# A change to a kernel

A Trainium2 kernel in raw Bass. Each change is traced through the code before it is run; then its result is given, and at the end why.

## The inputs

The reference program's inputs, by name, type and shape:

~~~text
x: float32 [32, 56, 128]
ctx_768: float32 [32, 1500, 96]
g_xattn: float32 [4]
g_ffn: float32 [4]
L0_xattn_Wq: float32 [128, 128]
L0_xattn_bq: float32 [128]
L0_xattn_Wk: float32 [96, 128]
L0_xattn_bk: float32 [128]
L0_xattn_Wv: float32 [96, 128]
L0_xattn_bv: float32 [128]
L0_xattn_Wo: float32 [128, 128]
L0_xattn_bo: float32 [128]
L0_xattn_ln_gamma: float32 [128]
L0_xattn_ln_beta: float32 [128]
L0_ffn_gate_w: float32 [128, 64]
L0_ffn_gate_b: float32 [64]
L0_ffn_w1: float32 [64, 128, 512]
L0_ffn_b1: float32 [64, 512]
L0_ffn_w2: float32 [64, 512, 128]
L0_ffn_b2: float32 [64, 128]
L1_xattn_Wq: float32 [128, 1024]
L1_xattn_Wk: float32 [96, 1024]
L1_xattn_Wv: float32 [96, 1024]
L1_xattn_Wo: float32 [1024, 128]
L1_xattn_bo: float32 [128]
L1_ffn_router_w: float32 [128, 16]
L1_ffn_wg_r: float32 [16, 128, 32]
L1_ffn_wu_r: float32 [16, 128, 32]
L1_ffn_wd_r: float32 [16, 32, 128]
L1_ffn_wg_s: float32 [2, 128, 64]
L1_ffn_wu_s: float32 [2, 128, 64]
L1_ffn_wd_s: float32 [2, 64, 128]
L2_xattn_W_d2v: float32 [128, 96]
L2_xattn_b_d2v: float32 [128]
L2_xattn_W_img: float32 [128, 128]
L2_xattn_b_img: float32 [128]
L2_xattn_W_txt: float32 [128, 128]
L2_xattn_b_txt: float32 [128]
L2_xattn_W_att0: float32 [64, 128]
L2_xattn_b_att0: float32 [64]
L2_xattn_W_att1: float32 [64, 128]
L2_xattn_b_att1: float32 [64]
L2_xattn_W_f1: float32 [512, 256]
L2_xattn_b_f1: float32 [512]
L2_xattn_W_f2: float32 [128, 512]
L2_xattn_b_f2: float32 [128]
L2_ffn_gate_w: float32 [128, 8]
L2_ffn_sw_gate: float32 [128, 128]
L2_ffn_sw_up: float32 [128, 128]
L2_ffn_sw_down: float32 [128, 128]
L2_ffn_ew_gate: float32 [8, 128, 128]
L2_ffn_ew_up: float32 [8, 128, 128]
L2_ffn_ew_down: float32 [8, 128, 128]
L3_xattn_Wq: float32 [128, 128]
L3_xattn_bq: float32 [128]
L3_xattn_Wk: float32 [96, 128]
L3_xattn_bk: float32 [128]
L3_xattn_Wv: float32 [96, 128]
L3_xattn_bv: float32 [128]
L3_xattn_Wo: float32 [128, 128]
L3_xattn_bo: float32 [128]
L3_ffn_w1: float32 [512, 128]
L3_ffn_b1: float32 [512]
L3_ffn_w2: float32 [128, 512]
L3_ffn_b2: float32 [128]
~~~

## The kernel

This version passes the check below. Parts that the changes do not touch are left out, as marked.

~~~python
from contextlib import ExitStack
import numpy as np
import concourse.bass as bass
from concourse import mybir
F32 = mybir.dt.float32
F32R = mybir.dt.float32r
BF16 = mybir.dt.bfloat16
I16 = mybir.dt.int16
I32 = mybir.dt.int32
U32 = mybir.dt.uint32
ALU = mybir.AluOpType
ACT = mybir.ActivationFunctionType
AX = mybir.AxisListType
B, NQ, D = 32, 56, 128
NK, DC = 1500, 96
# ... lines 16 to 19 left out
NT = T // TT
H = 16
# ... lines 22 to 26 left out
KA = DC + 1
KM = DC + 2
LN_EPS = 1e-5
MAGIC = 1.5 * 2.0 ** 23
# ... lines 31 to 33 left out
        self.sem = nc.alloc_semaphore(name)
        self.base = 0
    def at(self, n):
        return self.base + n
class Core:
    def __init__(self, nc, ctx, d, out):
        self.nc, self.ctx, self.d, self.out = nc, ctx, d, out
        self.ps = ctx.enter_context(nc.psum_tensor("ps", [128, 8, 512], F32))
        self.xT = self.sb("xT", [D, T])
        self.xn = self.sb("xn", [D, T])
# ... lines 44 to 53 left out
    def sb(self, name, shape, dt=F32, ctx=None):
        return (ctx or self.ctx).enter_context(self.nc.sbuf_tensor(name, shape, dt))
    def sig(self, name):
        s = Signal(self.nc, f"{name}_{self.part}")
        self.signals.append(s)
        return s
# ... lines 60 to 64 left out
                def _(pool):
                    nc.clear_and_free_semaphores([s.sem for s in old])
# ... lines 67 to 78 left out
    def linker(self, eng, which):
        s = self.step[which]
        def link(ins):
            ins.then_inc(s.sem, 1)
            s.base += 1
            eng.wait_ge(s.sem, s.base)
        return link
# ... lines 86 to 89 left out
def v(core, name, p=128):
    n = VECS.index(name)
    return core.vec[0:p, n:n + 1]
# ... lines 93 to 98 left out
        def _(sp):
            sp.dma_start(core.xT[:, :], d["xT"]).then_inc(loaded.sem, 16)
            sp.dma_start(core.vec[:, :], d["vec"]).then_inc(loaded.sem, 16)
            sp.dma_start(g_in[:, :], d["gates"]).then_inc(loaded.sem, 16)
            sp.wait_ge(loaded.sem, 48)
        @block.scalar
        def _(act):
            act.wait_ge(loaded.sem, 48)
            nc.scalar.activation(core.tg[:, :], g_in[:, :], ACT.Tanh).then_inc(consts.sem, 1)
        @block.vector
        def _(dve):
            nc.vector.memset(core.J[:, :], 1.0 / D).then_inc(consts.sem, 1)
            nc.vector.memset(core.ones[:, :], 1.0).then_inc(consts.sem, 1)
            nc.vector.memset(core.eps[:, :], LN_EPS).then_inc(consts.sem, 1)
# ... lines 113 to 127 left out
def layer_norm(core, src, dst, tag, finish=None, loads=None):
    nc, ps = core.nc, core.ps
    mean, cen, sq, var, std, inv, spread = (core.mean_ready, core.centred, core.squared, core.var_ready,
                                            core.std_ready, core.inverse_ready, core.inverse_spread)
# ... lines 132 to 142 left out
                def _(sp):
                    loads(sp)
# ... lines 145 to 159 left out
            def _(act):
                for c in range(NCH):
                    act.wait_ge(cen.sem, cen.at(c + 1))
                    nc.scalar.activation(x2[:, columns(c)], xc[:, columns(c)], ACT.Square).then_inc(sq.sem, 1)
                act.wait_ge(var.sem, var.at(1))
                nc.scalar.activation(sd[:, :], ps[:, 4, 0:CH], ACT.Sqrt, bias=core.eps[:, :]).then_inc(std.sem, 1)
# ... lines 166 to 186 left out
        def _(dve):
            link = core.linker(dve, "dve")
            link(nc.vector.scalar_tensor_tensor(out=core.xT[:, :], in0=src[:, :],
                                                scalar=core.tg[:, gate:gate + 1], in1=core.xT[:, :],
                                                op0=ALU.mult, op1=ALU.add))
CS = 4
# ... lines 193 to 203 left out
        projected, squared, reduced, maxed, summed, ones_row = (core.sig(f"cs_{n}") for n in (
            "projected", "squared", "reduced", "maxed", "summed", "ones_row"))
# ... lines 206 to 217 left out
            def _(pool):
                nc.gpsimd.memset(ct[DC:KA, :, :], 1.0).then_inc(ones_row.sem, 1)
# ... lines 220 to 279 left out
            def _(sp):
                sp.dma_start(wq[:, :], d["L0_Wq"]).then_inc(w_in.sem, 16)
# ... lines 282 to 316 left out
HB = B // 2
NP = HB // 2
QV = H // 4 * NQ
def fold_weights(core, L, M, N, cq, scale, keep_max, dh, values):
    nc, d, ps = core.nc, core.d, core.ps
# ... lines 322 to 340 left out
            def _(sp):
                for dst, name in loads:
                    sp.dma_start(dst, d[f"{L}_{name}"]).then_inc(w_in.sem, 16)
                sp.wait_ge(w_in.sem, nw)
# ... lines 345 to 378 left out
    nc, ps = core.nc, core.ps
# ... lines 380 to 383 left out
        def _(pe):
            with pe.Fori(0, nch) as c:
                for h in range(H):
                    w = qa if h % 2 == 0 else qd_
                    pe.wait_ge(w.sem, w.at(8 * c + h // 2 + 1))
                    nc.tensor.matmul(ps[0:KA, h % 8, 0:CH], M[:, h, :],
                                     src[:, bass.ds(c * CH + half * nch * CH, CH)],
                                     start=True, stop=True).then_inc(qmm.sem, 1)
# ... lines 392 to 438 left out
def attention_normed(core, L, qn, bo, rk, bit, image):
    nc, d, ps = core.nc, core.d, core.ps
    S = {n: core.sig(f"{L}_{n}").sem for n in NORMED_SIGNALS}
    VALUE_STEPS, IMAGE_STEPS, PAIR_STEP = (1, 2, 3, 4), (5, 7, 9), 5
    with ExitStack() as ctx:
        def sb(n, shape, dt=F32):
            return core.sb(f"{L}_{n}", shape, dt, ctx)
# ... lines 446 to 455 left out
        IR, IQ = sb("img_r", [DC, 500]), sb("img_q", [DC, 500], BF16)
        IO = [sb(f"img_o{c}", [128, 500], I16) for c in range(3)]
        SB = [ps[:, 0:2, 0:HALF], ps[:, 2:4, 0:HALF]]
        first = Batch(None, 0)
# ... lines 460 to 495 left out
        with nc.Block() as block:
# ... lines 497 to 503 left out
                def store_image(b):
                    for c in range(3):
                        sp.wait_ge(S["img_seen"], b.lin(3, c + 1))
                        sp.dma_start(image.first[bass.ds(b.lin(1, 0), 1), :, columns(c)]
                                     .rearrange("o p n -> (o p) n"), IO[c][:, :]).then_inc(S[f"img_out{c}"], 16)
# ... lines 509 to 593 left out
                    nc.tensor.matmul(image_bank(c), bit.q["d2v"][:, 0, :], IQ[:, :],
                                     start=True, stop=True).then_inc(S["img_made"], 1)
# ... lines 596 to 741 left out
            def _(dve):
# ... lines 743 to 756 left out
                def round_image(b, c):
# ... lines 758 to 768 left out
                def see_image(b, c):
# ... lines 770 to 834 left out
WIDE = {"raw_in0": 16 * NP, "raw_in1": 16 * NP, "hi_in0": 16 * NP, "hi_in1": 16 * NP,
        "keys_split0": 3 * NP, "keys_split1": 3 * NP, "rows_in0": 16 * NP, "rows_in1": 16 * NP,
        "qb_ready0": NP, "qb_ready1": NP, "ctr_in0": 16 * NP, "ctr_in1": 16 * NP,
        "chunk_scored": 24 * NP, "chunk_maxed": 24 * NP, "max_ready": 2 * NP,
# ... lines 839 to 846 stand in the diff
    cq = core.sb(f"{L}_cq", [KA, H], F32, outer)
    S = {n: core.sig(f"{L}_{n}") for n in [*WIDE, "ones_set"]}
    with outer:
        fold_weights(core, L, M, N, cq, scale, True, 64, None)
        for half in range(2):
# ... lines 852 to 859 stand in the diff
        return S[name].sem, S[name].at(n)
    def sb(name, shape, dt=F32):
        return core.sb(f"{tag}_{name}", shape, dt, ctx)
# ... lines 863 to 874 left out
    mu = sb("mu", [TT, 8])
# ... lines 876 to 881 stand in the diff
    def two(ap):
# ... lines 883 to 887 left out
    def batch(ap, i, s):
        return ap[bass.ds(2 * i + s + b0, 1), :, :].rearrange("o p n -> (o p) n")
    def negated(i, s):
# ... lines 891 to 896 stand in the diff
            body(i, True, True, True)
        for i in range(NP - last, NP):
            body(i, True, i + 1 < NP, i + 2 < NP)
    with nc.Block() as block:
# ... lines 901 to 956 left out
                                        ).then_inc(S["u_normed"].sem, 1)
# ... lines 958 to 985 left out
        def _(pe):
            def chunks(i, s, k, ahead=False):
# ... lines 988 to 990 left out
                if not ahead:
                    pe.wait_ge(*at("chunk_maxed", 24 * i + 12 * s + k))
                elif 12 * s + k >= 2:
                    pe.wait_ge(*at("chunk_maxed", 12 * s + k - 1))
# ... lines 995 to 1000 left out
            def project(i):
                pe.wait_ge(*at("u_normed", 2 * i + 3))
# ... lines 1003 to 1006 left out
                mm.then_inc(S["projected"].sem, 1)
# ... lines 1008 to 1021 left out
            def weigh(i, n):
# ... lines 1023 to 1026 left out
                pe.wait_ge(*at("exped", 24 * i + n + 3))
                for a in range(2):
# ... lines 1029 to 1034 stand in the diff
                        pe.wait_ge(*at("chunk_maxed", 24 * i + 24 + k + 1))
                    project(i - 1)
            def body(i, prev, nxt, after):
                for k in range(24):
# ... lines 1039 to 1048 stand in the diff
                        score(i + 1, k - 22)
                    if k % KT == 0:
                        aside(i, k, prev, nxt)
                        weigh(i, k)
            pe.wait_ge(S["ones_set"].sem, 2 * half + 2)
            for k in range(24):
                chunks(0, k // 12, k % 12, True)
            pe.wait_ge(*at("chunk_maxed", 24))
# ... lines 1057 to 1059 left out
            pe.wait_ge(*at("u_normed", 2 * NP))
            project(NP - 1)
        @block.scalar
        def _(act):
            act.sem_inc(S["exped"].sem, 2)
            act.sem_inc(S["u_copied"].sem, 1)
            def out(i):
                act.wait_ge(*at("projected", i + 1))
                nc.scalar.activation(core.OT[:, bass.ds((2 * i + b0) * NQ, 2 * NQ)], ps[:, 6, 0:2 * NQ],
                                     ACT.Identity, bias=bo).then_inc(S["out_copied"].sem, 1)
            def copy_sums(i, s):
# ... lines 1071 to 1078 stand in the diff
                        copy_sums(i - 1, 1)
                    if n == 13:
# ... lines 1081 to 1083 left out
                    nc.scalar.activation(two(P[:, n % 2, :]), SB[n % 2], ACT.Exp
                                         ).then_inc(S["exped"].sem, 1)
            pairs(act, body)
            copy_sums(NP - 1, 1)
            out(NP - 1)
        @block.vector
        def _(dve):
            dve.sem_inc(S["weighed"].sem, 2)
            dve.sem_inc(S["u_normed"].sem, 1)
            def chunk_max(i, s, k, ahead=False):
                bank = 0 if ahead and k % 2 == 1 else 6
                dve.wait_ge(*at("chunk_scored", 24 * i + 12 * s + k + 1))
                nc.vector.tensor_reduce(mp[:, 2 * k:2 * k + 2], ps[0:TT, bank:bank + 2, 0:500],
                                        AX.X, ALU.max).then_inc(S["chunk_maxed"].sem, 1)
                if k < 11:
                    return
                dve.wait_ge(*at("chunk_maxed", 24 * i + 12 * s + 12))
# ... lines 1101 to 1103 left out
                nc.vector.tensor_scalar(negated(i, s), mu[:, :], -1.0, None, ALU.mult
                                        ).then_inc(S["max_negated"].sem, 1)
# ... lines 1106 to 1111 stand in the diff
                        chunk_max(i + 1, k // 12, k % 12)
                    if k == 3 and prev:
# ... lines 1114 to 1121 stand in the diff
        S[name].base += n
class Batch:
# ... lines 1124 to 1145 left out
def attention_clipped(core, L, src, bo, scale, clip, csum):
    nc, d, ps = core.nc, core.d, core.ps
    S = {n: core.sig(f"{L}_{n}").sem for n in CLIP_SIGNALS}
    outer = ExitStack()
    ok = core.sb(f"{L}_ok", [128, 2 * QV], F32, outer)
    with outer:
        with ExitStack() as ctx:
            clipped_pass(core, L, S, src, bo, scale, clip, ok, ctx)
        N = core.sb(f"{L}_N", [KA, H, D], F32, outer)
        fold_values(core, L, N)
        uniform_if_nan(core, L, N, ok, csum, bo, outer)
def fold_values(core, L, N):
    nc, d, ps = core.nc, core.d, core.ps
    w_in, made, copied = (core.sig(f"{L}_{n}") for n in ("n_w_in", "n_made", "n_copied"))
    with ExitStack() as c2:
        wva = core.sb(f"{L}_wva", [DH, H, KA], F32, c2)
        wo = core.sb(f"{L}_wo", [DH, H, D], F32, c2)
        with nc.Block() as block:
            @block.sync
            def _(sp):
                for dst, name in ((wva, "WvA"), (wo, "Wo")):
                    sp.dma_start(dst[:, :, :], d[f"{L}_{name}"]).then_inc(w_in.sem, 16)
                sp.wait_ge(w_in.sem, 32)
            @block.tensor
            def _(pe):
                pe.wait_ge(w_in.sem, 32)
                for h in range(H):
                    mm = nc.tensor.matmul(ps[0:KA, 4 + h // 4, h % 4 * D:(h % 4 + 1) * D], wva[:, h, :],
                                          wo[:, h, :], start=True, stop=True)
                mm.then_inc(made.sem, 1)
            @block.vector
            def _(dve):
                dve.wait_ge(made.sem, 1)
                for g in range(4):
                    nc.vector.tensor_copy(N[:, 4 * g:4 * g + 4, :].rearrange("p h n -> p (h n)"),
                                          ps[0:KA, 4 + g, :]).then_inc(copied.sem, 1)
def clipped_pass(core, L, S, src, bo, scale, clip, ok, ctx):
    nc, d, ps = core.nc, core.d, core.ps
    def sb(n, shape, dt=F32, c=ctx):
        return core.sb(f"{L}_{n}", shape, dt, c)
# ... lines 1186 to 1198 left out
    zero, most = sb("zero", [TT, 8]), sb("most", [TT, 8])
    nm, r1, ST = sb("nm", [TT, 8]), sb("r1", [TT, 8]), sb("st", [TT, 32])
    b0, b1 = sb("b0", [TT, 8], BF16), sb("b1", [TT, 8], BF16)
# ... lines 1202 to 1233 left out
        of = {"values": b + 1, "keys": b + 3, "turn": b + 1, "sums": b - 2, "project": b - 3}[kind]
# ... lines 1235 to 1362 left out
                nc.gpsimd.tensor_tensor(UN[:, :, :], UE[:, :, :], RD[:, :, :], ALU.mult).then_inc(S["u_normed"], 1)
# ... lines 1364 to 1690 left out
            nc.vector.tensor_tensor(ok[:, :], ok[:, :], ok[:, :], ALU.is_equal).then_inc(S["seen"], 1)
            dve.wait_ge(S["seen"], 1)
def uniform_if_nan(core, L, N, okays, csum, bo, ctx):
    nc, ps = core.nc, core.ps
# ... lines 1695 to 1717 left out
        def _(pe):
            pe.wait_ge(reduced.sem, 2)
            nc.tensor.matmul(ps[:, 0, 0:1], core.ones[:, :], row_bad[:, :], start=True,
                             stop=True).then_inc(spread.sem, 1)
            for h in range(H):
                mm = nc.tensor.matmul(ps[:, 1, 0:B], N[:, h, :], cm[:, :], start=(h == 0), stop=(h == H - 1))
            mm.then_inc(spread.sem, 1)
# ... lines 1725 to 1732 left out
        link(nc.vector.scalar_tensor_tensor(out=V, in0=hot, scalar=-1e30, in1=V, op0=ALU.mult, op1=ALU.add))
# ... lines 1734 to 1753 left out
    nc, d, ps = core.nc, core.d, core.ps
    R = E0 * CAP
# ... lines 1756 to 1759 left out
        def sb(n, shape, dt=F32, c=ctx):
            return core.sb(f"moe_{n}", shape, dt, c)
# ... lines 1762 to 1775 left out
            V, im, tmp, mask, cum = (sb(n, [TT, NT, E0], c=c1) for n in ("V", "im", "tmp", "mask", "cum"))
# ... lines 1777 to 2036 left out
                def _(pool):
                    for k in range(TOPK0):
                        for t in range(NT):
                            pool.indirect_dma_start(
                                out=yr[k][:, t, :], out_offset=None, in_=ydr,
                                in_offset=bass.IndirectOffsetOnAxis(ap=row[k][:, t:t + 1], axis=0),
                                bounds_check=R - 1, oob_is_err=False).then_inc(S[f"gathered{k}"], 16)
# ... lines 2044 to 2060 left out
                def _(pe):
                    pe.wait_ge(S["mixed"], 1)
                    for t in range(NT):
                        mm = nc.tensor.transpose(ps[:, t // 4, (t % 4) * TT:(t % 4 + 1) * TT], yr[0][:, t, :],
                                                 core.ident[0:TT, 0:TT])
                        if t % 4 == 3:
                            mm.then_inc(S["mix_turned"], 1)
def gated_experts(core, L, tag, n_exp, n_chunk, eps, gate):
    nc, d, ps = core.nc, core.d, core.ps
# ... lines 2070 to 2072 left out
        def sb(n, shape, dt=F32):
            return core.sb(f"{L}f_{n}", shape, dt, ctx)
# ... lines 2075 to 2077 left out
        V, im, tmp, hot0, hot1 = (sb(n, [TT, NT, n_exp]) for n in ("V", "im", "tmp", "hot0", "hot1"))
# ... lines 2079 to 2087 left out
        S = {n: core.sig(f"{L}f_{n}").sem for n in names}
# ... lines 2089 to 2097 left out
        layer_norm(core, core.xT, core.xn, tag, loads=loads)
        with nc.Block() as block:
            @block.gpsimd
            def _(pool):
                nc.gpsimd.iota(imi[:, :], pattern=[[1, n_exp]], base=-n_exp,
                               channel_multiplier=0).then_inc(S["iota"], 1)
# ... lines 2104 to 2117 left out
            def _(act):
                act.wait_ge(S["shifted"], 1)
                nc.scalar.activation(V[:, :, :], V[:, :, :], ACT.Exp).then_inc(S["exped"], 1)
# ... lines 2121 to 2157 left out
        feed_forward(core, S, n_chunk, (wg, wu, wd), (sg, t1, hh), gate, ex=ex, combT=combT)
def feed_forward(core, S, n_chunk, weights, bufs, gate, ex=None, combT=None, b1=None, b2=None):
    nc, ps = core.nc, core.ps
    wg, wu, wd = weights
    sg, t1, hh = bufs
    with nc.Block() as block:
# ... lines 2164 to 2195 left out
        def _(act):
            if wu is None:
                act.sem_inc(S["hidden"], 2)
            with act.Fori(0, NCH) as i:
                for c in range(n_chunk):
                    s = c % 2
                    act.wait_ge(S["lifted"], n_of(i, c) + 1)
                    if wu is None:
                        act.wait_ge(S["lowered"], free(i, c))
                        nc.scalar.activation(hh[:, s, :], ps[:, 3 * s, 0:CH], ACT.Gelu,
                                             bias=b1[c]).then_inc(S["hidden"], 1)
# ... lines 2207 to 2236 left out
def binarized_mlp(core, gate):
    nc, d, ps = core.nc, core.d, core.ps
    with ExitStack() as ctx:
        def sb(n, shape):
            return core.sb(f"bin_{n}", shape, F32, ctx)
# ... lines 2242 to 2246 left out
        S = {n: core.sig(f"bin_{n}").sem for n in ("w_in", "signed", "binarized", "turned", "lifted",
# ... lines 2248 to 2250 left out
            def _(sp):
                sp.dma_start(w[:, 0:4, :], d["L3_w1"]).then_inc(S["w_in"], 16)
                sp.dma_start(w[:, 4:8, :], d["L3_w2"]).then_inc(S["w_in"], 16)
            @block.scalar
            def _(act):
                act.wait_ge(S["w_in"], 32)
                nc.scalar.activation(sgn[:, :, :], w[:, :, :], ACT.Sign).then_inc(S["signed"], 1)
# ... lines 2258 to 2275 left out
            def _(pe):
                pe.wait_ge(S["binarized"], 1)
                for n in range(8):
                    mm = nc.tensor.transpose(ps[:, n // 4, (n % 4) * 128:(n % 4 + 1) * 128], w[:, n, :],
                                             core.ident[:, :])
                mm.then_inc(S["turned"], 1)
# ... lines 2282 to 2285 left out
BIT_COUNT = {"d2v": DC * 128, "img": 128 * 128, "txt": 128 * 128, "att0": 128 * 64, "att1": 128 * 64,
             "f1": 256 * 512, "f2": 512 * 128}
QMAX = 127.0
EARLY = ("d2v", "img")
# ... lines 2290 to 2296 stand in the diff
    def __init__(self, core, ctx):
        self.core, self.q = core, {}
# ... lines 2299 to 2301 left out
        self.inv = core.sb("bit_inv", [128, 6], F32, ctx)
# ... lines 2303 to 2308 left out
    def new_signals(self):
        self.turned, self.one, self.spread = (self.core.sig(f"bit_{n}") for n in ("turned", "one", "spread"))
    def weight(self, n):
        return list(BITS).index(n)
def quantize_weights(core, bit, names):
    nc, d, ps = core.nc, core.d, core.ps
    with ExitStack() as ctx:
# ... lines 2316 to 2323 left out
        with nc.Block() as block:
            @block.sync
            def _(sp):
                for n in BW:
                    sp.dma_start(w[n][:, :, :], d[f"bit_{n}"]).then_inc(w_in.sem, 16)
            @block.tensor
            def _(pe):
                pe.wait_ge(summed.sem, 1)
                nc.tensor.matmul(ps[:, 0, 0:len(BITS)], core.ones[:, :], tot[:, :], start=True,
                                 stop=True).then_inc(spread.sem, 1)
            @block.vector
            def _(dve):
# ... lines 2336 to 2338 left out
                for n, (p, k, o) in BW.items():
                    i = bit.weight(n)
                    o = 64 if n.startswith("att") else o
                    link(nc.vector.tensor_reduce(tot[0:p, i:i + 1], w[n][:, :, 0:o], AX.XY, ALU.add,
                                                 apply_absolute_value=True))
# ... lines 2344 to 2358 left out
def input_scale(core, bit, col, p, k, weights):
    nc, ps = core.nc, core.ps
    with nc.Block() as block:
        @block.tensor
        def _(pe):
            nc.tensor.transpose(ps[0:1, 0, 0:p], col, core.ident[0:p, 0:p]).then_inc(bit.turned.sem, 1)
            pe.wait_ge(bit.one.sem, bit.one.at(1))
            nc.tensor.matmul(ps[:, 1, 0:1], core.ones[0:1, :], bit.small[0:1, 0:1], start=True,
                             stop=True).then_inc(bit.spread.sem, 1)
# ... lines 2368 to 2383 left out
def affine_most(core, bit, dst, most, least, w_in):
# ... lines 2385 to 2387 left out
    with ExitStack() as ctx:
        ends = core.sb(f"img_ends_{w_in}", [128, 2], F32, ctx)
        with nc.Block() as block:
            @block.vector
            def _(dve):
                link = core.linker(dve, "dve")
                link(nc.vector.tensor_reduce(ends[:, 0:1], most, AX.X, ALU.max))
                link(nc.vector.tensor_reduce(ends[:, 1:2], least, AX.X, ALU.min))
# ... lines 2396 to 2508 stand in the diff
    order = [(0, 0), (0, 1), (0, 2)]
    for i in range(NPB):
        order.append((1, i))
# ... lines 2512 to 2518 stand in the diff
    AHEAD = 4
    with ExitStack() as ctx:
        V = VI[:, :].bitcast(BF16)
        jimg = bit.weight("img")
        Y = core.sb("bat_y", [128, NK], F32, ctx)
# ... lines 2524 to 2535 left out
        add = core.sb("bat_add", [D, 2 * NQ], F32, ctx)
        sm = core.sb("bat_sm", [128, 2, 4], F32, ctx)
        S = {n: core.sig(f"bat_{n}").sem for n in
# ... lines 2539 to 2548 stand in the diff
                    a, i = order[j]
                    if j >= 1:
                        pe.wait_ge(S["q_copied"], j)
                    if j >= 3:
                        pe.wait_ge(S["add_made"], j - 2)
                    if a == 1:
                        pe.wait_ge(S["fused"], place[0, i] + 1)
                    nc.tensor.matmul(ps[:, 7, 0:2 * NQ], WT[:, a, :], columns(i), start=True,
                                     stop=True).then_inc(S["q_made"], 1)
                def scores(j):
                    i = order[j][1]
                    pe.wait_ge(S["parts_ready"], j + 1)
                    pe.wait_ge(S["rounded"], 2 * i + 2)
# ... lines 2562 to 2583 left out
                def values(b, tiles, bank):
                    pe.wait_ge(S["rounded"], b + 1)
# ... lines 2586 to 2662 left out
            def _(act):
                def copy_query(j):
# ... lines 2665 to 2667 left out
                    nc.scalar.activation(QW[:, :, :].rearrange("p s q -> p (s q)"), ps[:, 7, 0:2 * NQ],
                                         ACT.Copy).then_inc(S["q_copied"], 1)
                def copy_values(b, lo, hi, bank):
# ... lines 2671 to 2674 left out
                    nc.scalar.activation(VT[k % 4][:, b % 2, lo:hi, :].rearrange("p t n -> p (t n)"),
                                         ps[0:KP, bank, :].bitcast(BF16)[:, 0:(hi - lo) * 128],
                                         ACT.Copy).then_inc(S["vt_copied"], 1)
                def exponential(j):
# ... lines 2679 to 2682 left out
                    nc.scalar.activation(P[:, :].rearrange("p (a m) -> p a m", a=3), ps[:, 0:3, 0:500],
                                         ACT.Exp, bias=sm[:, c, 0:1], scale=cs[:, a, 0:1],
                                         accum_out=sm[:, c, 1:2]).then_inc(S["exped"], 1)
                def copy_out(j):
                    act.wait_ge(S["o_turned"], j + 1)
                    nc.scalar.activation(OT[:, :, :].rearrange("p s q -> p (s q)"), ps[:, 7, 0:128],
                                         ACT.Copy).then_inc(S["ot_copied"], 1)
                def make_add(j):
                    a = order[j][0]
                    act.wait_ge(S["projected"], j + 1)
                    if j >= 1:
                        act.wait_ge(S["fused"], j)
# ... lines 2695 to 2700 stand in the diff
                                         scale=bit.out[:, jimg:jimg + 1], bias=v(core, "img")
                                         ).then_inc(S["valued"], 1)
# ... lines 2703 to 2737 left out
            def _(dve):
# ... lines 2739 to 2765 left out
                def round_value(b):
                    dve.wait_ge(S["valued"], b + 1)
                    nc.vector.tensor_scalar(Y[:, :], Y[:, :], bit.inv[:, 2:3], MAGIC, ALU.mult, ALU.add
                                            ).then_inc(S["scaled"], 1)
                    dve.wait_ge(S["scaled"], b + 1)
                    nc.vector.tensor_scalar(V[:, b * NK:(b + 1) * NK], Y[:, :], -MAGIC, None, ALU.add
                                            ).then_inc(S["rounded"], 1)
# ... lines 2773 to 2795 left out
            def _(pool):
# ... lines 2797 to 2813 left out
                def fuse(j):
                    i = order[j][1]
                    pool.wait_ge(S["add_made"], j + 1)
                    nc.gpsimd.tensor_tensor(columns(i), columns(i), add[:, :], ALU.add
                                            ).then_inc(S["fused"], 1)
# ... lines 2819 to 2826 left out
def quantized(core, bit, link, dst, src, k, tmp, p=128):
# ... lines 2828 to 2830 left out
def bit_linear(core, bit, name, q, dst, relu, tag):
    nc, ps = core.nc, core.ps
    p, kt, outs = BITS[name]
    j = bit.weight(name)
    S = {n: core.sig(f"{tag}_{n}").sem for n in ("made", "copied")}
    no = outs // 128
    with nc.Block() as block:
        @block.tensor
        def _(pe):
            for o in range(no):
                for c in range(NCH):
# ... lines 2842 to 2847 left out
                    mm.then_inc(S["made"], 1)
        @block.scalar
        def _(act):
            for o in range(no):
                bias = v(core, name if no == 1 else f"{name}_{o}")
                for c in range(NCH):
                    n = o * NCH + c
                    act.wait_ge(S["made"], n + 1)
                    nc.scalar.activation(dst[:, o, c * CH:(c + 1) * CH], ps[:, n % 8, 0:CH],
                                         ACT.Relu if relu else ACT.Identity, scale=bit.out[:, j:j + 1],
                                         bias=bias).then_inc(S["copied"], 1)
def bit_attention(core, bit, image):
    nc, ps = core.nc, core.ps
    with ExitStack() as ctx:
        bit.new_signals()
        bit.room(LATE, ctx)
# ... lines 2864 to 2880 stand in the diff
                    def _(dve):
                        f(core.linker(dve, "dve"))
            with ExitStack() as c2:
# ... lines 2884 to 2886 left out
                with_block(lambda link: link(nc.vector.tensor_reduce(
                    tm[:, :], core.xn[:, :], AX.X, ALU.max, apply_absolute_value=True)))
# ... lines 2889 to 2895 stand in the diff
            hh = core.sb("bit_hh", [D, 4, T], F32, c2)
# ... lines 2897 to 2902 stand in the diff
                link(nc.vector.tensor_reduce(tm[:, 1:2], avg[:, :], AX.X, ALU.max, apply_absolute_value=True))
                link(nc.vector.tensor_tensor(tm[:, 2:3], tm[:, 0:1], tm[:, 1:2], ALU.max))
            def rounded(link):
# ... lines 2906 to 2919 left out
def build(nc, d, out):
    with ExitStack() as ctx:
        core = Core(nc, ctx, d, out)
# ... lines 2923 to 2928 left out
        bit, image = Bit(core, ctx), Image(core)
# ... lines 2930 to 2938 left out
        layer_norm(core, core.OT, core.xn, "o0", gamma_beta)
        add_gated(core, core.xn, 0)
        core.new_signals()
# ... lines 2942 to 2949 stand in the diff
        core.new_signals()
        layer_norm(core, core.xT, core.xn, "a2")
        bit_attention(core, bit, image)
# ... lines 2953 to 2968 left out
        def _(sp):
            sp.dma_start(core.out, core.xT[:, :]).then_inc(stored.sem, 16)
            sp.wait_ge(stored.sem, 16)
# ... lines 2972 to 2976 left out
    ctx = f["ctx_768"]
# ... lines 2978 to 2994 left out
    for L, dh in (("L0", 8), ("L1", 64), ("L3", 8)):
# ... lines 2996 to 3076 left out
~~~

## The check

Each version is built for the chip and then run in the instruction-level simulator with its race detector on. The run must end, and the outputs must be finite and agree with the reference within bounds. A version can fail by a data race, a semaphore race, a deadlock, NaN or inf, wrong values, a read of memory that it has not written, or a refusal by the build. The simulator fills memory that was never written with NaN and refuses most reads of bytes that still belong to an earlier tile.

## Change 1, to the kernel above

~~~diff
--- before.py
+++ after.py
@@ -839,8 +839,11 @@
         "max_negated": 2 * NP, "max_in0": 16 * NP, "max_in1": 16 * NP,
         "scored": 24 * NP, "exped": 24 * NP + 2, "weighed": 24 * NP + 2, "u_copied": 2 * NP + 1,
         "den_out": 32 * NP, "den_stored": 32 * NP, "den_in": 32 * NP, "den_inverted": 2 * NP,
-        "u_normed": 2 * NP + 1, "projected": NP, "out_copied": NP}
-def attention_wide(core, L, src, bo, scale):
+        "u_normed": 2 * NP + 1, "projected": NP, "out_copied": NP,
+        "img_in": 96 * NP, "img_valued": 6 * NP, "img_scaled": 6 * NP, "img_rounded": 6 * NP,
+        "img_made": 6 * NP, "img_kept": 6 * NP, "img_seen": 6 * NP, "img_out0": 48 * NP, "img_out1": 48 * NP}
+IMAGE_AT = (1, 4, 7, 13, 16, 19)
+def attention_wide(core, L, src, bo, scale, bit, image):
     outer = ExitStack()
     N = core.sb(f"{L}_N", [KA, H, D], F32, outer)
     M = core.sb(f"{L}_M", [D, H, KA], F32, outer)
@@ -852,8 +855,8 @@
             with ExitStack() as ctx:
                 qp = core.sb(f"{L}_qp{half}", [DC + 8, HB, HQ], F32, ctx)
                 make_queries(core, qp, M, cq, src, scale, half)
-                attend_wide(core, f"{L}{half}", S, qp, N, bo, half, ctx)
-def attend_wide(core, tag, S, qp, N, bo, half, ctx):
+                attend_wide(core, f"{L}{half}", S, qp, N, bo, half, ctx, bit, image)
+def attend_wide(core, tag, S, qp, N, bo, half, ctx, bit, image):
     nc, d, ps = core.nc, core.d, core.ps
     b0 = half * HB
     def at(name, n):
@@ -876,6 +879,10 @@
     mc = sb("mc", [TT, HB, 8])
     dn, dr = (qp[DC:DC + 8, n, 0:TT] for n in range(2))
     RB = sb("rb", [DC, HQ])
+    IX, IQ = sb("img_x", [128, 500], I16), sb("img_q", [128, 500], BF16)
+    IY = sb("img_y", [128, 500])
+    IO = [sb(f"img_o{s}", [128, 500], I16) for s in range(2)]
+    jin = bit.weight("d2v")
     den = nc.dram_tensor(f"{tag}_den", (1, HQ), F32).ap()
     SB = [ps[0:KP, 0:2, 0:HALF], ps[0:KP, 2:4, 0:HALF]]
     U = ps[0:KA, 4:6, 0:HALF]
@@ -891,6 +898,10 @@
         return mc[:, bass.ds(2 * i + s, 1), :].rearrange("p o n -> p (o n)")
     def folded(i, s):
         return qp[0:DC, bass.ds(2 * i + s, 1), :].rearrange("p o n -> p (o n)")
+    def image_part(t, i, c):
+        return t[bass.ds(2 * i + (c // 3 + b0), 1), :, c % 3 * 500:(c % 3 + 1) * 500].rearrange("o p n -> (o p) n")
+    def image_column(t, i, c):
+        return t[:, bass.ds(6 * i + (c + 3 * b0), 1)]
     def pairs(eng, body, last=1):
         body(0, False, True, True)
         with eng.Fori(1, NP - last) as i:
@@ -1029,6 +1040,18 @@
                     mm = nc.tensor.matmul(U[:, a, :], CN[s][:, j, :], P[:, n % 2, a * HALF:(a + 1) * HALF],
                                           start=(j == 0), stop=(j == KT - 1))
                 mm.then_inc(S["weighed"].sem, 1)
+            def make_image(i, k, nxt):
+                if k not in IMAGE_AT:
+                    return
+                c = IMAGE_AT.index(k)
+                pe.wait_ge(*at("img_rounded", 6 * i + c + 1))
+                if nxt:
+                    pe.wait_ge(*at("chunk_maxed", 24 * i + 24 + k + 1))
+                else:
+                    pe.wait_ge(*at("chunk_maxed", 24 * i + 24))
+                    pe.wait_ge(*at("img_kept", 6 * i + c))
+                nc.tensor.matmul(ps[:, 7, 0:500], bit.q["img"][:, 0, :], IQ[:, :], start=True, stop=True
+                                 ).then_inc(S["img_made"].sem, 1)
             def aside(i, k, prev, nxt):
                 if k == 10 and prev:
                     if nxt:
@@ -1039,10 +1062,13 @@
                     if nxt:
                         if k == 11 and prev:
                             pe.wait_ge(*at("out_copied", i))
+                        if k - 1 in IMAGE_AT:
+                            pe.wait_ge(*at("img_kept", 6 * i + IMAGE_AT.index(k - 1) + 1))
                         chunks(i + 1, k // 12, k % 12)
                     if k % KT:
                         weigh(i, k)
                         aside(i, k, prev, nxt)
+                        make_image(i, k, nxt)
                     if k + 2 < 24:
                         score(i, k + 2)
                     elif nxt:
@@ -1071,8 +1097,44 @@
                 act.wait_ge(*at("weighed", 24 * i + 12 * s + 14))
                 act.wait_ge(*at("u_normed", 2 * i + s + 1))
                 nc.scalar.activation(two(UE[:, :]), U, ACT.Copy).then_inc(S["u_copied"].sem, 1)
+            def load_image(i, c):
+                act.dma_start(IX[:, :], image_part(image.first, i, c)).then_inc(S["img_in"].sem, 16)
+            def value(i, c, again=True):
+                act.wait_ge(*at("img_in", 96 * i + 16 * c + 16))
+                if again:
+                    act.wait_ge(*at("img_rounded", 6 * i + c))
+                nc.scalar.activation(IY[:, :], IX[:, :], ACT.Identity, scale=bit.out[:, jin:jin + 1],
+                                     bias=v(core, "d2v")).then_inc(S["img_valued"].sem, 1)
+            def keep_image(i, c, again):
+                act.wait_ge(*at("img_made", 6 * i + c + 1))
+                if again:
+                    act.wait_ge(*at("img_seen", 6 * i + c - 1))
+                    act.wait_ge(*at(f"img_out{c % 2}", 48 * i + 16 * (c // 2)))
+                nc.scalar.activation(IO[c % 2][:, :], ps[:, 7, 0:500], ACT.Copy,
+                                     accum_out=image_column(image.sums, i, c)).then_inc(S["img_kept"].sem, 1)
+            def store_image(i, c):
+                act.wait_ge(*at("img_kept", 6 * i + c + 1))
+                act.dma_start(image_part(image.second, i, c), IO[c % 2][:, :]
+                              ).then_inc(S[f"img_out{c % 2}"].sem, 16)
+            def image_step(i, n, prev, nxt):
+                for c, k in enumerate(IMAGE_AT):
+                    if n == k + 2:
+                        keep_image(i, c, prev or c >= 2)
+                    if n == k + 3:
+                        store_image(i, c)
+                        if c < 5 or nxt:
+                            value(i, c + 1) if c < 5 else value(i + 1, 0)
+                    if n == k + 4 and (c < 4 or nxt):
+                        j = (i, c + 2) if c < 4 else (i + 1, c - 4)
+                        act.wait_ge(*at("img_valued", 6 * i + c + 2))
+                        load_image(*j)
+            load_image(0, 0)
+            value(0, 0, False)
+            act.wait_ge(*at("img_valued", 1))
+            load_image(0, 1)
             def body(i, prev, nxt, after):
                 for n in range(24):
+                    image_step(i, n, prev, nxt)
                     if n == 12 and prev:
                         out(i - 1)
                     if n == 1 and prev:
@@ -1106,6 +1168,20 @@
             def invert(i, s):
                 dve.wait_ge(*at("den_out", 32 * i + 16 * s + 16))
                 nc.vector.reciprocal(dr, dn).then_inc(S["den_inverted"].sem, 1)
+            def round_image(i, c, again=True):
+                dve.wait_ge(*at("img_valued", 6 * i + c + 1))
+                nc.vector.tensor_scalar(IY[:, :], IY[:, :], bit.inv[:, 1:2], MAGIC, ALU.mult, ALU.add
+                                        ).then_inc(S["img_scaled"].sem, 1)
+                dve.wait_ge(*at("img_scaled", 6 * i + c + 1))
+                if again:
+                    dve.wait_ge(*at("img_made", 6 * i + c))
+                nc.vector.tensor_scalar(IQ[:, :], IY[:, :], -MAGIC, None, ALU.add
+                                        ).then_inc(S["img_rounded"].sem, 1)
+            def see_image(i, c):
+                dve.wait_ge(*at("img_kept", 6 * i + c + 1))
+                nc.vector.tensor_reduce(image_column(image.most, i, c), IO[c % 2][:, :], AX.X, ALU.max)
+                nc.vector.tensor_reduce(image_column(image.least, i, c), IO[c % 2][:, :], AX.X, ALU.min
+                                        ).then_inc(S["img_seen"].sem, 1)
             def body(i, prev, nxt, after):
                 for k in range(24):
                     if nxt:
@@ -1114,8 +1190,16 @@
                         invert(i - 1, 1)
                     if k == 15:
                         invert(i, 0)
+                    for c, at_ in enumerate(IMAGE_AT):
+                        if k == at_ + 1:
+                            see_image(i, c)
+                        if k == at_ + 2 and c < 5:
+                            round_image(i, c + 1)
+                        if k == at_ + 2 and c == 5 and nxt:
+                            round_image(i + 1, 0)
             for k in range(24):
                 chunk_max(0, k // 12, k % 12, True)
+            round_image(0, 0, False)
             pairs(dve, body)
             invert(NP - 1, 1)
     for name, n in WIDE.items():
@@ -2290,7 +2374,10 @@
 LATE = ("txt", "att0", "att1", "f1", "f2")
 class Image:
     def __init__(self, core):
-        self.first = core.nc.dram_tensor("img_first", (B, 128, NK), I16).ap()
+        self.first, self.second = (core.nc.dram_tensor(f"img_{n}", (B, 128, NK), I16).ap()
+                                   for n in ("first", "second"))
+        self.sums = core.sb("img_sums", [128, 3 * B])
+        self.largest = core.sb("img_largest", [128, 2])
         self.most = core.sb("img_most", [128, 3 * B])
         self.least = core.sb("img_least", [128, 3 * B])
 class Bit:
@@ -2396,113 +2483,6 @@
                 link(nc.vector.tensor_scalar(ends[:, :], ends[:, :], bit.out[:, j:j + 1], v(core, w_in),
                                              ALU.mult, ALU.add))
                 link(nc.vector.tensor_reduce(dst, ends[:, :], AX.X, ALU.max, apply_absolute_value=True))
-def split_most(core, bit, dst, most, least):
-    nc = core.nc
-    j = bit.weight("img")
-    with ExitStack() as ctx:
-        ends = core.sb("img_ends", [128, 4], F32, ctx)
-        def raw(t):
-            return t[:, 2:B:3]
-        def mapped(t):
-            return t[:, 0:30].rearrange("p (g r) -> p g r", r=3)[:, :, 0:2]
-        with nc.Block() as block:
-            @block.vector
-            def _(dve):
-                link = core.linker(dve, "dve")
-                link(nc.vector.tensor_reduce(ends[:, 0:1], raw(most), AX.X, ALU.max))
-                link(nc.vector.tensor_reduce(ends[:, 1:2], raw(least), AX.X, ALU.min))
-                link(nc.vector.tensor_scalar(ends[:, 0:2], ends[:, 0:2], bit.out[:, j:j + 1], v(core, "img"),
-                                             ALU.mult, ALU.add))
-                link(nc.vector.tensor_reduce(ends[:, 2:3], mapped(least), AX.XY, ALU.max))
-                link(nc.vector.tensor_reduce(ends[:, 3:4], least[:, 30:B], AX.X, ALU.max))
-                link(nc.vector.tensor_reduce(dst, ends[:, :], AX.X, ALU.max, apply_absolute_value=True))
-def second_image(core, bit, V, image, isum, most, least):
-    nc, d, ps = core.nc, core.d, core.ps
-    jin, jout = bit.weight("d2v"), bit.weight("img")
-    def direct(n):
-        return n % 3 == 2
-    with ExitStack() as ctx:
-        X = [core.sb(f"im2_x{s}", [128, NK], I16, ctx) for s in range(2)]
-        Y = [core.sb(f"im2_y{s}", [128, NK], F32, ctx) for s in range(2)]
-        R = core.sb("im2_r", [128, NK], F32, ctx)
-        Q = [core.sb(f"im2_q{s}", [128, NK], BF16, ctx) for s in range(2)]
-        A = [core.sb(f"im2_a{s}", [128, NK], F32, ctx) for s in range(2)]
-        S = {n: core.sig(f"im2_{n}").sem for n in ("x_in0", "x_in1", "valued", "scaled", "rounded", "lifted",
-                                                    "kept", "mapped", "seen")}
-        def made(n):
-            return ps[:, 4 * (n % 2):4 * (n % 2) + 3, 0:500]
-        def indirect(n):
-            return sum(1 for m in range(n) if not direct(m))
-        with nc.Block() as block:
-            @block.sync
-            def _(sp):
-                for n in range(B):
-                    if n >= 2:
-                        sp.wait_ge(S["valued"], n - 1)
-                    sp.dma_start(X[n % 2][:, :], image.first[n, :, :]).then_inc(S[f"x_in{n % 2}"], 16)
-            @block.scalar
-            def _(act):
-                def value(n):
-                    act.wait_ge(S[f"x_in{n % 2}"], 16 * (n // 2) + 16)
-                    if n >= 2:
-                        act.wait_ge(S["scaled"], n - 1)
-                    nc.scalar.activation(Y[n % 2][:, :], X[n % 2][:, :], ACT.Identity,
-                                         scale=bit.out[:, jin:jin + 1], bias=v(core, "d2v")
-                                         ).then_inc(S["valued"], 1)
-                value(0)
-                value(1)
-                for n in range(B):
-                    act.wait_ge(S["lifted"], n + 1)
-                    nc.scalar.activation(V[:, n * NK:(n + 1) * NK].rearrange("p (a m) -> p a m", a=3), made(n),
-                                         ACT.Copy, accum_out=isum[:, n:n + 1]).then_inc(S["kept"], 1)
-                    if not direct(n):
-                        if n >= 2:
-                            act.wait_ge(S["seen"], n - 1)
-                        nc.scalar.activation(A[n % 2][:, :].rearrange("p (a m) -> p a m", a=3), made(n),
-                                             ACT.Identity, scale=bit.out[:, jout:jout + 1], bias=v(core, "img")
-                                             ).then_inc(S["mapped"], 1)
-                    if n + 2 < B:
-                        value(n + 2)
-            @block.tensor
-            def _(pe):
-                for n in range(B):
-                    pe.wait_ge(S["rounded"], n + 1)
-                    if n >= 2:
-                        pe.wait_ge(S["kept"], n - 1)
-                        pe.wait_ge(S["seen"], n - 1)
-                    for a in range(3):
-                        mm = nc.tensor.matmul(ps[:, 4 * (n % 2) + a, 0:500], bit.q["img"][:, 0, :],
-                                              Q[n % 2][:, a * 500:(a + 1) * 500], start=True, stop=True)
-                    mm.then_inc(S["lifted"], 1)
-            @block.vector
-            def _(dve):
-                link = core.linker(dve, "dve")
-                link(nc.vector.memset(most[:, :], 0.0))
-                link(nc.vector.memset(least[:, :], 0.0))
-                def round_value(n):
-                    dve.wait_ge(S["valued"], n + 1)
-                    if n >= 1:
-                        dve.wait_ge(S["rounded"], n)
-                    nc.vector.tensor_scalar(R[:, :], Y[n % 2][:, :], bit.inv[:, 1:2], MAGIC, ALU.mult, ALU.add
-                                            ).then_inc(S["scaled"], 1)
-                    dve.wait_ge(S["scaled"], n + 1)
-                    if n >= 2:
-                        dve.wait_ge(S["lifted"], n - 1)
-                    nc.vector.tensor_scalar(Q[n % 2][:, :], R[:, :], -MAGIC, None, ALU.add
-                                            ).then_inc(S["rounded"], 1)
-                round_value(0)
-                for n in range(B):
-                    if n + 1 < B:
-                        round_value(n + 1)
-                    if direct(n):
-                        dve.wait_ge(S["kept"], n + 1)
-                        nc.vector.tensor_reduce(most[:, n:n + 1], made(n), AX.XY, ALU.max)
-                        nc.vector.tensor_reduce(least[:, n:n + 1], made(n), AX.XY, ALU.min
-                                                ).then_inc(S["seen"], 1)
-                    else:
-                        dve.wait_ge(S["mapped"], indirect(n + 1))
-                        nc.vector.tensor_reduce(least[:, n:n + 1], A[n % 2][:, :], AX.X, ALU.max,
-                                                apply_absolute_value=True).then_inc(S["seen"], 1)
 ATTENDS = ("att0", "att1")
 NPB = B // 2
 def attend_order():
@@ -2512,7 +2492,7 @@
         if i + 3 < NPB:
             order.append((0, i + 3))
     return order
-def bit_attend(core, bit, VI, FU):
+def bit_attend(core, bit, VI, FU, image):
     nc, d, ps = core.nc, core.d, core.ps
     order = attend_order()
     NJ, place = len(order), {t: j for j, t in enumerate(order)}
@@ -2539,10 +2519,18 @@
              ("ready", "padded", "w_turned", "wt_copied", "q_made", "q_copied", "hi_made", "hi_off",
               "mid_made", "parts_ready", "scored", "max_taken", "maxed", "exped", "inverted", "turned",
               "pt_copied", "v_turned", "vt_copied", "weighed", "o_scaled", "o_turned", "ot_copied",
-              "projected", "add_made", "fused", "valued", "scaled", "rounded")}
+              "projected", "add_made", "fused", "valued", "scaled", "rounded",
+              "v_in0", "v_in1", "v_in2", "v_in3")}
         def columns(i):
             return FU[:, 2 * i * NQ:2 * (i + 1) * NQ]
         with nc.Block() as block:
+            @block.sync
+            def _(sp):
+                for b in range(B):
+                    if b >= 4:
+                        sp.wait_ge(S["valued"], b - 3)
+                    sp.dma_start(VI[:, b * NK:(b + 1) * NK], image.second[b, :, :]
+                                 ).then_inc(S[f"v_in{b % 4}"], 16)
             @block.tensor
             def _(pe):
                 def query(j):
@@ -2695,6 +2683,7 @@
                     nc.scalar.activation(add[:, :], ps[:, 7, 0:2 * NQ], ACT.Identity, scale=cs[:, a, 2:3],
                                          bias=cs[:, a, 3:4]).then_inc(S["add_made"], 1)
                 def value(b):
+                    act.wait_ge(S[f"v_in{b % 4}"], 16 * (b // 4) + 16)
                     if b >= 1:
                         act.wait_ge(S["rounded"], b)
                     nc.scalar.activation(Y[:, :], VI[:, b * NK:(b + 1) * NK], ACT.Identity,
@@ -2864,17 +2853,11 @@
         FU = core.sb("bit_fused", [D, 1, T], F32, ctx)
         isum = core.sb("bit_isum", [128, B], F32, ctx)
         avg = core.sb("bit_avg", [128, B], F32, ctx)
-        vmax = core.sb("bit_vmax", [128, 3], F32, ctx)
-        most = core.sb("bit_most", [128, B], F32, ctx)
-        least = core.sb("bit_least", [128, B], F32, ctx)
         quantize_weights(core, bit, LATE)
         with ExitStack() as c1:
             V = core.sb("bit_V", [128, B * NK], I16, c1)
-            affine_most(core, bit, vmax[:, 0:1], image.most[:, :], image.least[:, :], "d2v")
-            input_scale(core, bit, vmax[:, 0:1], 128, 1, ["img"])
-            second_image(core, bit, V, image, isum, most, least)
-            split_most(core, bit, vmax[:, 1:2], most, least)
-            input_scale(core, bit, vmax[:, 1:2], 128, 2, ["att0", "att1"])
+            affine_most(core, bit, image.largest[:, 1:2], image.most[:, :], image.least[:, :], "img")
+            input_scale(core, bit, image.largest[:, 1:2], 128, 2, ["att0", "att1"])
             def with_block(f):
                 with nc.Block() as block:
                     @block.vector
@@ -2889,7 +2872,7 @@
                 input_scale(core, bit, tm[:, :], 128, 3, ["txt"])
                 with_block(lambda link: quantized(core, bit, link, q[:, :], core.xn[:, :], 3, tmp[:, :]))
                 bit_linear(core, bit, "txt", [q], FU, False, "btxt")
-            bit_attend(core, bit, V, FU[:, 0, :])
+            bit_attend(core, bit, V, FU[:, 0, :], image)
         with ExitStack() as c2:
             tmp = core.sb("bit_tmp2", [D, 4, T], F32, c2)
             qf = core.sb("bit_qf", [D, 4, T], BF16, c2)
@@ -2897,6 +2880,8 @@
             tm = core.sb("bit_tm2", [128, 4], F32, c2)
             j = bit.weight("img")
             def inputs(link):
+                link(nc.vector.tensor_reduce(isum[:, :], image.sums[:, :].rearrange("p (b c) -> p b c", c=3),
+                                             AX.X, ALU.add))
                 link(nc.vector.tensor_scalar(avg[:, :], isum[:, :], bit.out[:, j:j + 1], None, ALU.mult))
                 link(nc.vector.tensor_scalar(avg[:, :], avg[:, :], 1.0 / NK, v(core, "img"), ALU.mult, ALU.add))
                 link(nc.vector.tensor_reduce(tm[:, 0:1], FU[:, 0, :], AX.X, ALU.max, apply_absolute_value=True))
@@ -2942,8 +2927,11 @@
         layer_norm(core, core.xT, core.xn, "f0")
         experts0(core, 1)
         core.new_signals()
+        bit.new_signals()
+        affine_most(core, bit, image.largest[:, 0:1], image.most[:, :], image.least[:, :], "d2v")
+        input_scale(core, bit, image.largest[:, 0:1], 128, 1, ["img"])
         layer_norm(core, core.xT, core.xn, "a1")
-        attention_wide(core, "L1", core.xn, v(core, "L1_bo"), 0.125)
+        attention_wide(core, "L1", core.xn, v(core, "L1_bo"), 0.125, bit, image)
         add_gated(core, core.OT, 2)
         core.new_signals()
         gated_experts(core, "L1", "f1", 16, 5, 1e-9, 3)
~~~

### Trace

1. Hunks in order.
 - WIDE gains nine image counters, and IMAGE_AT = (1, 4, 7, 13, 16, 19) is new.
 - `attention_wide` and `attend_wide` take `bit, image`.
 - New SBUF per half: `IX`, `IQ`, `IY` and two `IO` slots.
 - New helpers: `image_part` and `image_column`.
 - PE: `make_image` into PSUM bank 7, plus an `img_kept` wait before `chunks`.
 - ACT: load, value, keep and store, with DMAs on its own queue.
 - DVE: `round_image` and `see_image`.
 - `Image` gains DRAM `second` and SBUF `sums`, `largest`.
 - `split_most` and `second_image` go, and their waits with them.
 - `bit_attend` gets a sync stream loading `VI` from `image.second`, with `v_in0..3`.
 - `bit_attention` drops `vmax`, `most`, `least`; `isum` is now reduced from `sums`.
 - `build` runs `affine_most` and `input_scale` for "img" before layer norm a1.

2. Counts. NP = 32//2//2 = 8. Per half, `value` runs once in the preamble, then five times per pair, plus once where `nxt`: 1 + 40 + 7 = 48 = 6*NP. `round_image` has the same form, also 48. Make, keep and see run 6 times per pair. Loads: two in the preamble, four per pair, two more per pair with `nxt`: 2 + 32 + 14 = 48, times 16 = 768 = 96*NP. Stores per slot: 3 per pair, 48*NP. All bases agree.

3. Indices. `2 * i + (c // 3 + b0)` tops out at 14 + 1 + 16 = 31, inside B. `image_column` gives 6i + c + 3*b0, at most 42 + 5 + 48 = 95, inside 96. It equals 3*batch + c%3, which is what `"p (b c) -> p b c", c=3` expects.

4. Bank 7. Can `make_image` hit a chunk still being reduced? At k=1 it waits for `chunk_maxed` 24i+26, the count after chunk 1 of pair i+1. The next `chunks`, k=2, waits for `img_kept` 6i+1. `project` uses bank 6 only, at k=10, when image 2 (k=7) was already kept before chunk 8. In the last pair nothing refills bank 7, and `img_kept` 6i+c orders consecutive images. PE against ACT and DVE on bank 7 is therefore closed.

5. Is there a cycle? Middle trip, image c=1 at k=4. PE needs `img_rounded` 6i+2; DVE issues that at its k=3, after `img_valued` 6i+2; ACT issues that at n=4, after exp(3), whose score PE issued at k=1. PE's weigh(4) needs exp(4), which follows at ACT n=4. PE then makes the image, issues score(6), and at k=5 waits for `img_kept`. ACT reaches `keep_image` at n=6 after exp(5), scored at PE k=3. DVE's chunk_max 5 waits on that PE chunk and its `see_image` on the same keep. No loop appears. Wrap: `value(i+1, 0)` is at n=22, its load at n=20 after `img_valued` 6i+6 (n=19), and DVE rounds it at k=21. DVE's k=3 `invert` depends on ACT's n=1 `copy_sums`, which comes earlier.

6. Buffer reuse inside a half. `IX`: each load waits for the value that read it. `IY`: `value` waits for `img_rounded` 6i+c. `IQ`: the second rounding op waits for `img_made` 6i+c. `IO`: keep (i,c) waits for `img_seen` 6i+c-1 and for `img_out{c%2}` at 16*(3i + c//2), exactly the earlier stores of that slot. For i=1, c=0 that is 48, three stores. Inside a half this holds.

7. Operands. The matmul takes bf16 `IQ` and `bit.q["img"]`, with 500 fp32 columns in one bank. ACT reads PSUM and writes int16 to SBUF; 128 rows of at most 127 give 16256 at most, provided the weights are ternary, so int16 fits. DVE reads int16 from SBUF. Each is legal. `bit.q["img"]` is EARLY; its filling call is in left-out lines.

8. Who sets the scale columns? `input_scale(..., 1, ["img"])` runs before a1, and `bit.new_signals()` precedes it. `bit.out` of "img" must outlive `quantize_weights(core, bit, LATE)`. The passing version used the "d2v" column after that same call, so the call does not overwrite such columns. `image.most` and `least` are reduced for "d2v" before `see_image` overwrites all 96 columns.

9. `bit_attend`. Load b waits for `valued` b-3, so load b-4 on the same semaphore has been consumed; b=4 waits for 1. `value` waits for 16*(b//4)+16. The `VI` slices are disjoint. No race inside this block.

10. The end of a half. Who waits for the last stores? In pair 7, `store_image(7, 4)` is issued at n=19 and `store_image(7, 5)` at n=22. The only waits on `img_out0` and `img_out1` printed are in `keep_image`. The largest is (7,5), which asks for 48*7+32 = 368 of 384 on `img_out1`; (7,4) asks 368 on `img_out0`. After `pairs(act, body)` ACT runs only `copy_sums(NP - 1, 1)` and `out(NP - 1)`. The diff leaves the attend_wide sync and pool parts untouched, so they cannot wait on names created here. The final store of each slot is never awaited in its half.

11. Does anything in the next half cover it? `base` rises by 384. In half 1, keep (0,0) and (0,1) have `again` False, so they write `IO[0]` and `IO[1]` without an `img_out` wait. The half-0 tiles were freed with `ctx`; the same allocation sequence gives the new ones the same bytes. The first wait is keep (0,2), at base+16, too late. Thus the DMA read of half 0's `IO[0]` and the ACT write of half 1's `IO[0]` have no semaphore between them.

12. Could the queue order close it? The Trainium skill, on DMA, says completion is not FIFO per issuing engine and names the completion semaphore as the ordering an author has. An engine reaching the block's end shows only that the DMA was issued. Elsewhere this kernel ends with `sp.wait_ge(stored.sem, 16)` after its output DMA. Whether the block's exit also waits for DMAs is not printed; the bare `sp` loads elsewhere have consumers, so they do not tell.

13. The same gap after half 1: stores (7,4) and (7,5) write batch 31 of `image.second`, which `bit_attend` reads with no wait on `img_out*`. The following `core.new_signals()` also clears those semaphores without such a wait. Both come later than the reuse in step 11.

14. Weighing. Counts, banks, indices and pipeline close; SBUF growth is about 6 KB per partition and the total cannot be formed. The fault met first would be `IO` reused in half 1 against half 0's unawaited stores, a data race by missing order, ahead of the DRAM read and the semaphore clear. The forecast is a data race, with doubt only because block exit might order DMAs.

Verdict before the run: it fails with a data race (chance of passing: 36 in 100).

### Result

The version failed with a semaphore race.

~~~text
SemaphoreRace: Pool (I-18758) clears semaphore 153:L1_img_out0_5 from 768 to 0 but is not ordered after these increments of it, which may then land after it:
  Activation (I-18217) (incremented it to 768)
~~~

## Trying a fix

Steps 10 and 13 found this. Activation's I-18217 brings L1_img_out0_5 to 768 = 2 * 384, half 1's last slot-0 store, and Pool's I-18758 clears it unawaited. Both slots need a final wait per half, which also covers the reuse in step 11.

~~~diff
--- before.py
+++ after.py
@@ -1149,4 +1149,6 @@
             copy_sums(NP - 1, 1)
             out(NP - 1)
+            for s in range(2):
+                act.wait_ge(*at(f"img_out{s}", 48 * NP))
         @block.vector
         def _(dve):
~~~

Each slot receives 24 stores of 16 per half, so 48 * NP = 384 above the base is reached exactly and the waits cannot deadlock. They put both clears, the reuse of `IO` and the reads of `image.second` behind the landed stores. No memory is added. The doubt is a fault that the clear hid, in `bit_attend` or in the scales and sums now made elsewhere; the printed counts there close. Chance of passing: 78 in 100.

The patched version passed the check.

The run confirms that the final waits order both clears; it does not show that half 0 needed its wait, and the patched version was not run on a chip. The patch cures the fault. It gives up the overlap of each half's last stores with what follows. Half 0's wait is likely more order than needed, since the load discussed below already orders the `IO` reuse. No other printed place needs mending.

## Why change 1 failed

The rule comes from the message: every increment of a semaphore must be ordered before its clear. Before the change `attend_wide` had no image stores, and printed loads such as `sp.wait_ge(loaded.sem, 48)` are awaited. A chip is exposed too: the Trainium skill's DMA page says that only the full increment shows landed data, and a late increment would corrupt a cleared, freed semaphore.

The trace in hindsight. Step 10 reached the cause. Step 13 named the failing event and put it aside as later than the `IO` reuse, and step 14 then forecast a data race on that reuse.

Step 11 overlooked an order. Half 1's `load_image(0, 0)` follows half 0's stores on the same ACT queue, and `value(0, 0, False)` waits for it before `keep_image` can write `IO`. Within one ring a later packet's write comes after an earlier packet's read. Both DMAs span 128 partitions, so they likely use the same rings, and the stores' reads of `IO` are then finished. By itself this rule does not order a data write after an earlier write.

In half 1 no awaited ACT DMA is printed after its last stores: the last load, of image (7,5), is issued at n=17, before `store_image(7, 4)` at n=19.

Step 12's doubt is answered by the message: leaving the block did not order this increment before the clear. The read of batch 31 in step 13 was a second gap in the failing version; the final waits close it, although no run reported it.

To carry over. When a change adds increments of a semaphore, such as those of DMA stores, compare the final count with the largest value ever waited for. If the last increments go unawaited, look first at the clear of those semaphores, then at buffer reuse and at readers of the stored data.
